# A change to a kernel

A Trainium2 kernel in raw Bass. Each change is traced through the code before it is run; then its result is given, and at the end why.

## The inputs

The reference program's inputs, by name, type and shape:

~~~text
x: float32 [1, 256, 256]
ctx_768: float32 [1, 4096, 192]
mask_1x1xSxS2_bk0: bool [1, 1, 256, 4096]
L0_xattn_ln_gamma: float32 [256]
L0_xattn_ln_beta: float32 [256]
L0_xattn_Wq: float32 [256, 1024]
L0_xattn_Wkv: float32 [192, 2048]
L0_xattn_Wo: float32 [1024, 256]
L0_xattn_bo: float32 [256]
L0_attn_Wqkv_w: float32 [768, 256]
L0_attn_Wqkv_b: float32 [768]
L0_attn_proj: float32 [24, 16]
L0_attn_out_w: float32 [256, 256]
L0_attn_out_b: float32 [256]
L0_ffn_w_q: float32 [2048, 256]
L0_ffn_keys: float32 [8, 64, 2, 128]
L0_ffn_expert_down: float32 [4096, 256]
L0_ffn_expert_up: float32 [4096, 256]
L0_ffn_norm_w: float32 [256]
L1_xattn_Wq: float32 [256, 256]
L1_xattn_bq: float32 [256]
L1_xattn_Wk: float32 [192, 256]
L1_xattn_bk: float32 [256]
L1_xattn_Wv: float32 [192, 256]
L1_xattn_bv: float32 [256]
L1_attn_wq: float32 [256, 256]
L1_attn_bq: float32 [256]
L1_attn_wk: float32 [256, 256]
L1_attn_bk: float32 [256]
L1_attn_wv: float32 [256, 256]
L1_attn_bv: float32 [256]
L1_attn_wo: float32 [256, 256]
L1_attn_bo: float32 [256]
L1_ffn_W_gate_router: float32 [256, 8]
L1_ffn_expert_bias: float32 [8]
L1_ffn_Wg: float32 [8, 256, 192]
L1_ffn_Wu: float32 [8, 256, 192]
L1_ffn_Wd: float32 [8, 192, 256]
L1_ffn_Wg_s: float32 [256, 192]
L1_ffn_Wu_s: float32 [256, 192]
L1_ffn_Wd_s: float32 [192, 256]
~~~

## The kernel

This version passes the check below. Parts that the changes do not touch are left out, as marked.

~~~python
from contextlib import ExitStack
import numpy as np
import concourse.bass as bass
from concourse import mybir
ACT = mybir.ActivationFunctionType
ALU = mybir.AluOpType
AX = mybir.AxisListType
F32 = mybir.dt.float32
BF16 = mybir.dt.bfloat16
U32 = mybir.dt.uint32
I32 = mybir.dt.int32
U8 = mybir.dt.uint8
P = 128
T = 256
TT = T // P
D = 256
DC = D // P
CD = 192
S2 = 4096
BLK = 512
NBLK = S2 // BLK
KT_PER = BLK // P
XH, XD = 16, 64
XP = XH // 2
MASKED = -1e30
LH, LM = 16, 24
EXPERTS = 4096
# ... lines 28 to 33 stand in the diff
REM = FF - P
MOE_ORDER = (0, 1, 9, 2, 3, 10, 4, 5, 11, 6, 7, 12, 13, 8)
RING = (3, 4, 5, 6)
ACCS = ((0, 1), (7, 2))
UNITS = 2 * S2 // 1024
COLUMNS = ["L0_xattn_ln_gamma", "L0_xattn_ln_beta", "L0_ffn_norm_w", "L1_xattn_bq", "L1_attn_bq", "L1_attn_bk"]
EPS, RMS_EPS = 1e-5, 1e-6
SCALE_AND_EPS = [(1 + EPS, EPS * EPS), (1.0, EPS), (1 + RMS_EPS, EPS * RMS_EPS), (1.0, EPS), (1.0, EPS), (1.0, EPS)]
ROWS = ["L0_xattn_bo", "L0_attn_v_b", "L0_attn_out_b", "L1_attn_bv", "L1_attn_bo"]
class Chain:
    def __init__(self, eng, sem):
        self.eng, self.sem, self.n = eng, sem, 0
    def __call__(self, ins):
        self.n += 1
        ins.then_inc(self.sem, 1)
        self.eng.wait_ge(self.sem, self.n)
def build(nc, a, out):
    with ExitStack() as ctx:
        def sb(name, shape, dt=F32):
# ... lines 53 to 59 stand in the diff
        x_res = sb("x_res", [P, TT, D])
        xn = sb("xn", [P, TT, D])
        xnT = sb("xnT", [P, DC, T])
        bn = sb("bn", [P, TT, 6])
        mv = sb("mv", [P, TT, 2])
        rstd = sb("rstd", [P, TT])
        var = sb("var", [P, TT])
        root = sb("root", [P, TT])
        newton = sb("newton", [P, TT])
        columns = sb("columns", [P, len(COLUMNS) * DC])
        rows = sb("rows", [P, len(ROWS) * D])
        def column(name, c):
            k = COLUMNS.index(name) * DC + c
            return columns[:, k:k + 1]
        def row(name):
            k = ROWS.index(name) * D
            return rows[:, k:k + D].unsqueeze(1).to_broadcast([P, TT, D])
        region_a = sb("region_a", [P, 14336])
        region_g = sb("region_g", [P, 8192])
        keys = region_a[:, 0:4096].rearrange("p (m n) -> p m n", m=XP)
# ... lines 80 to 82 left out
        o_acc = region_g[:, 0:2048].rearrange("p (m n) -> p m n", m=XP)
        prob = region_g[:, 2048:4096].rearrange("p (b e k) -> p b e k", b=2, e=2)
        mask_w = region_g[:, 6144:8192]
        oT = region_g[:, 2048:4096].rearrange("p (c n) -> p c n", c=8)
# ... lines 87 to 103 left out
        def part(region, at, size):
            return region[:, at:at + size]
        q2T = part(region_a, 0, 1024).rearrange("p (c n) -> p c n", c=4)
        k2T = part(region_a, 1024, 1024).rearrange("p (c n) -> p c n", c=4)
        q2sq = part(region_a, 2048, 1024).rearrange("p (c n) -> p c n", c=4)
        k2sq = part(region_a, 3072, 1024).rearrange("p (c n) -> p c n", c=4)
        fq = part(region_a, 4096, 1024).rearrange("p (t h m) -> p t h m", t=TT, h=LH)
        fk = part(region_a, 5120, 1024).rearrange("p (t h m) -> p t h m", t=TT, h=LH)
        fqT = part(region_a, 6144, 1024).rearrange("p (c n) -> p c n", c=4)
        fkT = part(region_a, 7168, 1024).rearrange("p (c n) -> p c n", c=4)
        p2 = part(region_a, 8192, 4096).rearrange("p (b g t k) -> p b g t k", b=2, g=4, t=TT)
        p2T = [part(region_a, at, 2048).rearrange("p (g k) -> p g k", g=4) for at in (12288, 2048)]
        mixed = part(region_g, 0, 3072).rearrange("p (b g n) -> p b g n", b=2, g=4)
        v2 = part(region_g, 3072, TT * LH * 32).rearrange("p (t h d) -> p t h d", t=TT, h=LH)
        lin = part(region_g, 4672, TT * D).rearrange("p (t h d) -> p t h d", t=TT, h=LH)
        pvhT = part(region_g, 5184, 2048).rearrange("p (c w n) -> p c w n", c=4, w=2)
        att = part(region_g, 4160, TT * D).rearrange("p (t h d) -> p t h d", t=TT, h=LH)
        att_flat = part(region_g, 4160, TT * D).rearrange("p (t n) -> p t n", t=TT)
        attT = sb("attT", [P, DC, T])
        w_q3 = part(region_d, 0, 4096).rearrange("p (g d) -> p g d", g=2 * EH)
        keysT = part(region_u, 4224, 1024)
        downT = region_d[:, :].rearrange("p (c e) -> p c e", c=DC)
# ... lines 126 to 131 stand in the diff
        iota_h = part(region_a, 6400, GS * P // 2).bitcast(BF16).rearrange("p (l s) -> p l s", s=GS)
        chosen_h = part(region_a, 7424, 5 * P // 2).bitcast(BF16).rearrange("p (k n) -> p k n", k=5)
        rest_w = part(region_a, 7744, P)
        iota = part(region_a, 5120, P)
        chosenT = part(region_a, 5248, 3 * P).rearrange("p (s n) -> p s n", s=3)
        top = part(region_a, 5632, TT * 2 * EH * 8).rearrange("p (t g k) -> p t g k", t=TT, g=2 * EH)
        top_i = part(region_a, 5888, TT * 2 * EH * 8).bitcast(U32).rearrange("p (t g k) -> p t g k", t=TT, g=2 * EH)
        top_f = part(region_a, 6144, TT * 2 * EH * 8).rearrange("p (t g k) -> p t g k", t=TT, g=2 * EH)
        pairs = part(region_a, 0, TT * EH * 64).rearrange("p (t h k) -> p t h k", t=TT, h=EH)
        pick = part(region_a, 1024, 512).rearrange("p (k j) -> p k j", j=8)
        best = part(region_a, 2048, P).rearrange("p (t k) -> p t k", t=TT)
        best_i = part(region_a, 2176, P).bitcast(U32).rearrange("p (t k) -> p t k", t=TT)
        rank_i = part(region_a, 2304, 2 * P).bitcast(U32).rearrange("p (s t k) -> p s t k", s=2, t=TT)
        rank = part(region_a, 2560, 2 * P).rearrange("p (s t k) -> p s t k", s=2, t=TT)
        side = part(region_a, 2816, 2 * P).rearrange("p (s t k) -> p s t k", s=2, t=TT)
        expert = part(region_a, 3072, P).rearrange("p (t k) -> p t k", t=TT)
        expert_i = part(region_a, 3200, P).bitcast(U32).rearrange("p (t k) -> p t k", t=TT)
        split_i = part(region_a, 3328, 2 * P).bitcast(U32).rearrange("p (s t k) -> p s t k", s=2, t=TT)
        chosen = part(region_a, 3584, 3 * P).rearrange("p (s n) -> p s n", s=3)
        wq4 = part(qT_flat, 0, 512).rearrange("p (c n) -> p c n", c=DC)
        wk4T = part(qT_flat, 512, 2 * (CD + 1)).rearrange("p (c n) -> p c n", c=DC)
        wv4a = part(qT_flat, 898, D)
        wv4b = part(qT_flat, 1154, D)[0:CD - P + 1]
        ctxT_a = region_d[:, 0:S2]
        ctxT_b = region_d[:, S2:2 * S2]
        ctx_rows = part(region_a, 8192, S2 // P * CD).rearrange("p (k d) -> p k d", k=S2 // P)
        q4T = part(region_g, 0, 512).rearrange("p (c n) -> p c n", c=DC)
        qk_a = part(region_g, 512, T)
        qk_b = part(region_g, 768, P)
        p4 = part(region_g, 1024, 2048).rearrange("p (b k) -> p b k", b=2)
        p4T = part(region_g, 3072, 2048).rearrange("p (b k) -> p b k", b=2)
        o4 = part(region_g, 5120, TT * CD).rearrange("p (t d) -> p t d", t=TT)
        o4T_a = part(region_g, 5504, T)
        o4T_b = part(region_g, 5760, T)[0:CD - P + 1]
        nm4_half = sb("nm4_half", [P, TT, 2])
        nm4_run = sb("nm4_run", [P, TT])
        q_bk4 = sb("q_bk4", [P, TT])
        shift4 = sb("shift4", [P, TT])
        nm4_new = sb("nm4_new", [P, TT])
        diff4 = sb("diff4", [P, UNITS])
        alpha4 = sb("alpha4", [P, UNITS])
# ... lines 173 to 175 left out
        q5T = part(region_g, 0, 512).rearrange("p (c n) -> p c n", c=DC)
        k5T = part(region_g, 512, 512).rearrange("p (c n) -> p c n", c=DC)
        v5 = part(region_g, 1024, 512).rearrange("p (t n) -> p t n", t=TT)
        s5 = part(region_g, 1536, 512).rearrange("p (t n) -> p t n", t=TT)
        p5 = part(region_g, 2048, 512).rearrange("p (t n) -> p t n", t=TT)
        p5T = part(region_g, 2560, 512)
        keep5 = part(region_g, 6016, 512).rearrange("p (t n) -> p t n", t=TT)
        fill5 = part(region_g, 6528, 512).rearrange("p (t n) -> p t n", t=TT)
# ... lines 184 to 189 left out
        silu6 = part(region_g, 4096, 4 * T).rearrange("p (b n) -> p b n", b=4)
        h6 = part(region_g, 512, FT * T).rearrange("p (m n) -> p m n", m=FT)
# ... lines 192 to 257 left out
        sim_psum, down_psum, gelu_ready, chosen_ready, chosenT_psum = (
            sem(n) for n in ("sim_psum", "down_psum", "gelu_ready", "chosen_ready", "chosenT_psum"))
        hit_ready, hot_ready, mixw_psum, hidden_ready = (
            sem(n) for n in ("hit_ready", "hot_ready", "mixw_psum", "hidden_ready"))
# ... lines 262 to 274 left out
        def refine_rstd(dve, step):
            step(nc.vector.reciprocal(rstd[:, :], root[:, :]))
            step(nc.vector.scalar_tensor_tensor(newton[:, :], var[:, :], -0.5, rstd[:, :], ALU.mult, ALU.mult))
            step(nc.vector.tensor_tensor(newton[:, :], newton[:, :], rstd[:, :], ALU.mult))
            step(nc.vector.scalar_tensor_tensor(rstd[:, :], newton[:, :], 1.5, rstd[:, :], ALU.add, ALU.mult))
# ... lines 280 to 282 left out
        def layer_norm(dve, step, src, dst, after):
# ... lines 284 to 289 left out
            nc.vector.tensor_scalar(var[:, :], mv[:, :, 1], *SCALE_AND_EPS[norms[0]], ALU.mult, ALU.add).then_inc(var_ready, 1)
# ... lines 291 to 293 left out
            for t in range(TT):
                ins = nc.vector.tensor_scalar(dst[:, t], src(t), mv[:, t, 0:1], rstd[:, t:t + 1],
                                              ALU.subtract, ALU.mult)
                ins.then_inc(after, 1)
        def within(b, last):
            return nc.s_assert_within(b, 0, last)
        def kept(t):
            return x_res[:, t]
        def summed(banks):
            return lambda t: bank[banks[t]][:, 0:D]
        def add_residual(banks):
            for t in range(TT):
                nc.tensor.matmul(bank[banks[t]][:, 0:D], lhsT=ident[:, :], rhs=x_res[:, t, :], start=True, stop=False)
        def turn_xn(pe, nth, into, spare=0, spare_bank=7):
            for k in range(spare):
                nc.tensor.transpose(bank[spare_bank][:, k % 4 * P:(k % 4 + 1) * P], ident[:, :], ident[:, :])
            for t in range(TT):
                pe.wait_ge(xn_ready, TT * (nth - 1) + t + 1)
                for c in range(DC):
                    mm = nc.tensor.transpose(into[c][:, t * P:(t + 1) * P],
                                             xn[:, t, c * P:(c + 1) * P], ident[:, :])
                    if t == TT - 1:
                        mm.then_inc(xnT_psum, 1)
        def turn_and_project(pe, nth, src, banks, w, into):
            add_residual(into)
            pe.wait_ge(att_ready, nth)
            for c in range(DC):
                for t in range(TT):
                    mm = nc.tensor.transpose(bank[banks[c]][:, t * P:(t + 1) * P], src[:, t, c * P:(c + 1) * P],
                                             ident[:, :])
# ... lines 324 to 335 left out
        def keep_first(act, nth, banks):
            act.wait_ge(xn_ready, TT * nth - 1)
            nc.scalar.copy(x_res[:, 0], bank[banks[0]][:, 0:D]).then_inc(x_ready, 1)
        def keep_second(banks):
            nc.vector.tensor_copy(x_res[:, 1], bank[banks[1]][:, 0:D]).then_inc(x_ready, 1)
        block = ctx.enter_context(nc.Block())
        @block.sync
        def _(sp):
            sp.dma_start(x_res[:, :, :], a["x"].rearrange("(t p) d -> p t d", p=P)).then_inc(x_in, 16)
            sp.dma_start(ident[:, :], a["ident"]).then_inc(ident_in, 16)
# ... lines 346 to 351 left out
            for k in range(2):
                own, cols = slice(64 * k, 64 * k + 64), slice(1024 * k, 1024 * k + 1024)
                sp.dma_start(wkv[own, 1, cols], a["Wkv"][P:CD, cols]).then_inc(wkv_in, 16)
            sp.wait_ge(range_set, 1)
            first = sp.value_load(rng_i[0:1, 0:1], min_val=0, max_val=NBLK - 1)
            def load_block(b):
                sp.dma_start(ctx_a[:, :], a["ctxT"][0:P, bass.ds(b * BLK, BLK)]).then_inc(ctx_landed, 16)
                for k in range(2):
                    sp.dma_start(ctx_b[64 * k:64 * k + 64, :], a["ctxT"][P:CD, bass.ds(b * BLK, BLK)]
# ... lines 361 to 365 left out
            with sp.Fori(0, n_blocks) as i:
# ... lines 367 to 381 left out
            for c in range(2):
                sp.dma_start(up[:, c * 16:(c + 1) * 16], a["up"].rearrange("(h l) d -> l h d", l=P)[:, c * 16:(c + 1) * 16]
# ... lines 384 to 388 left out
            sp.dma_start(ctx_rows, a["ctx"].rearrange("(k p) d -> p k d", p=P)).then_inc(ctx_rows_in, 16)
            sp.wait_ge(down_psum, ET // 2)
# ... lines 391 to 411 left out
        def _(pe):
# ... lines 413 to 415 left out
            for k in range(14):
                nc.tensor.transpose(bank[3][:, k % 4 * P:(k % 4 + 1) * P], ident[:, :], ident[:, :])
# ... lines 418 to 431 left out
            def keys_and_values(p):
                own, s = slice(p * P, (p + 1) * P), slot_of("kv", p)
                half, k = p // KT_PER, p % KT_PER
                cols = slice(1024 + half * 512, 1024 + half * 512 + 512)
                tile = slice(k * P, (k + 1) * P)
                nc.tensor.matmul(bank[2 * s][:, :], lhsT=wkv[:, 0, own], rhs=ctx_a[:, :], start=True, stop=False)
                nc.tensor.matmul(bank[2 * s + 1][:, :], lhsT=ctx_a[:, tile], rhs=wkv[:, 0, cols],
                                 start=True, stop=False)
                nc.tensor.matmul(bank[2 * s][:, :], lhsT=wkv[0:64, 1, own], rhs=ctx_b[0:64, :],
# ... lines 441 to 449 left out
            def turn(p, t, base16, base32):
                u = 2 * p + t
                for e in range(2):
                    pe.wait_ge(prob_ready, base32 + (2 * u + e + 3))
                    pe.wait_ge((pT_even, pT_odd)[e], base16 + (u + 3))
                    for k in range(KT_PER):
                        mm = nc.tensor.transpose(bank[4 + e][:, k * P:(k + 1) * P],
                                                 prob[:, u % 2, e, k * P:(k + 1) * P], ident[:, :])
                    mm.then_inc(pT_psum, 1)
            def values(p, base8, base16):
# ... lines 460 to 462 left out
                for t in range(TT):
                    nc.tensor.transpose(into[:, T + t * P:T + (t + 1) * P],
                                        alpha[:, m, t].rearrange("p e d -> p (e d)"), ident[:, :])
# ... lines 466 to 475 left out
            with pe.Fori(0, n_blocks) as i:
                base8 = pe.snap(i * 8)
                base16 = pe.snap(i * 16)
                base32 = pe.snap(i * 32)
                base48 = pe.snap(i * 48)
                def scores(p, t):
# ... lines 482 to 490 left out
                    for e in range(2):
                        own = slice(64 * e, 64 * e + 64)
                        mm = nc.tensor.matmul(bank[2 * s + e][:, :], lhsT=qT[own, p, t * P:(t + 1) * P],
                                              rhs=keys[own, p, :], start=True, stop=True)
# ... lines 495 to 514 left out
            for t in range(TT):
                mm = nc.tensor.transpose(bank[0][:, t * P:(t + 1) * P], l_rep[:, t].rearrange("p g k -> p (g k)"),
                                         ident[:, :])
# ... lines 518 to 522 left out
            for j in range(2):
                for g in range(4):
                    own = slice(32 * g, 32 * g + 32)
                    mm = nc.tensor.matmul(bank[g][:, j * T:(j + 1) * T], lhsT=pick_pair[own, j, :], rhs=l_T[own, :],
# ... lines 527 to 563 left out
            def scores2(c):
# ... lines 565 to 568 left out
                for t in range(TT):
                    for g in range(4):
                        mm = nc.tensor.matmul(bank[4 + g][:, t * T:(t + 1) * T],
                                              lhsT=of_head(q2T, g, c, slice(t * P, (t + 1) * P)),
                                              rhs=of_head(k2T, g, c, slice(0, T)), start=True, stop=True)
# ... lines 574 to 589 left out
            def turn2(c, g):
# ... lines 591 to 594 left out
                for j in range(TT):
                    for t in range(TT):
                        mm = nc.tensor.transpose(bank[g % 2][:, (2 * j + t) * P:(2 * j + t + 1) * P],
                                                 p2[:, c % 2, g, t, j * P:(j + 1) * P], ident[:, :])
# ... lines 599 to 601 left out
            def values2(c):
# ... lines 603 to 606 left out
                for j in range(TT):
                    for g in range(4):
                        mm = nc.tensor.matmul(head_rows(c, g, slice(0, T)), lhsT=v2[:, j, 4 * c + g, :],
                                              rhs=p2T[c % 2][:, g, j * T:(j + 1) * T], start=j == 0, stop=j == TT - 1)
                mm.then_inc(pv2_psum, 1)
            def products(c):
# ... lines 613 to 616 left out
                for j, cols in ((0, slice(0, T)), (1, slice(P, T))):
                    for g in range(4):
                        mm = nc.tensor.matmul(bank[4 + g][:, j * T:j * T + T - j * P],
                                              lhsT=of_head(fkT, g, c, slice(j * P, (j + 1) * P)),
# ... lines 621 to 623 left out
            def mixed_values(c):
                pe.wait_ge(mix_ready, 4 * (c + 1))
                for g in range(4):
                    nc.tensor.matmul(head_rows(c, g, slice(T, 2 * T)), lhsT=v2[:, 0, 4 * c + g, :],
                                     rhs=mixed[:, c % 2, g, 0:T], start=True, stop=False)
                for g in range(4):
                    mm = nc.tensor.matmul(head_rows(c, g, slice(T + P, 2 * T)), lhsT=v2[:, 1, 4 * c + g, :],
                                          rhs=mixed[:, c % 2, g, T:T + P], start=False, stop=True)
                mm.then_inc(hv_psum, 1)
            def turn_features(f, first):
                for c in range(4):
                    for t in range(TT):
                        mm = nc.tensor.transpose(bank[first + c // 2][:, (c % 2) * T + t * P:(c % 2) * T + (t + 1) * P],
                                                 f[:, t, 4 * c:4 * c + 4, :].rearrange("p h m -> p (h m)"), ident[:, :])
                    if c % 2:
                        mm.then_inc(fT_psum, 1)
            def turn_back(c):
                pe.wait_ge(pvhT_ready, c + 1)
                for w in range(2):
                    for t in range(TT):
                        dst = bank[4 + 2 * w + t][:, c * P:(c + 1) * P] if c < 3 else bank[w][:, t * P:(t + 1) * P]
                        mm = nc.tensor.transpose(dst, pvhT[:, c, w, t * P:(t + 1) * P], ident[:, :])
# ... lines 646 to 680 left out
            for k in range(10):
                nc.tensor.transpose(bank[2][:, k % 4 * P:(k % 4 + 1) * P], ident[:, :], ident[:, :])
# ... lines 683 to 686 left out
            pe.wait_ge(x_ready, 3)
            for t in range(TT):
                for half in range(2):
                    for c in range(DC):
                        mm = nc.tensor.matmul(bank[2 + 2 * t + half][:, :], lhsT=xnT[:, c, t * P:(t + 1) * P],
                                              rhs=w_sim[:, c, half * 512:(half + 1) * 512],
                                              start=c == 0, stop=c == DC - 1)
                    mm.then_inc(sim_psum, 1)
            pe.wait_ge(experts_in, 32)
            for e in range(ET):
                b = e // 2
                if e % 2 == 0 and b >= 4:
                    pe.wait_ge(gelu_ready, b - 3)
                for c in range(DC):
                    mm = nc.tensor.matmul(bank[(6, 7, 0, 1)[b % 4]][:, (e % 2) * T:(e % 2 + 1) * T],
                                          lhsT=downT[:, c, e * P:(e + 1) * P], rhs=xnT[:, c, :],
                                          start=c == 0, stop=c == DC - 1)
                if e % 2:
                    mm.then_inc(down_psum, 1)
# ... lines 706 to 736 stand in the diff
            pe.wait_ge(xnT_ready, 8)
            pe.wait_ge(x_ready, 5)
            for m in range(DC):
                for c in range(DC):
                    mm = nc.tensor.matmul(bank[2][:, m * T:(m + 1) * T], lhsT=wq4[:, c, m * P:(m + 1) * P],
                                          rhs=xnT[:, c, :], start=c == 0, stop=c == DC - 1)
            mm.then_inc(q4_psum, 1)
            pe.wait_ge(q4_ready, 2)
            for c in range(DC):
                mm = nc.tensor.matmul(bank[3][:, 0:T], lhsT=wk4T[:, c, 0:P], rhs=q4T[:, c, :],
                                      start=c == 0, stop=c == DC - 1)
            mm.then_inc(qk4_psum, 1)
            for c in range(DC):
                for t in range(TT):
                    mm = nc.tensor.matmul(bank[4][64 * t:64 * t + 64, 0:P], lhsT=wk4T[:, c, P:CD],
                                          rhs=q4T[:, c, t * P:(t + 1) * P], start=c == 0, stop=c == DC - 1)
            mm.then_inc(qk4_psum, 1)
            for t in range(TT):
                for c in range(DC):
# ... lines 756 to 762 left out
            def keys4(i, half):
                return slice(i * 1024 + half * 512, i * 1024 + half * 512 + 512)
# ... lines 765 to 770 left out
            def scores4_b(i, half, t):
                own = slice(64 * t, 64 * t + 64)
                return nc.tensor.matmul(bank[2 * t + half][:, :], lhsT=qk_b[own, :], rhs=ctxT_b[own, keys4(i, half)],
                                        start=False, stop=True)
            def turn4(u):
                for half in range(2):
# ... lines 777 to 779 left out
                    for k in range(4):
                        mm = nc.tensor.transpose(bank[4 + half][:, k * P:(k + 1) * P],
                                                 p4[:, u % 2, half * 512 + k * P:half * 512 + (k + 1) * P], ident[:, :])
# ... lines 783 to 813 left out
            for t in range(TT):
                mm = nc.tensor.transpose(bank[0][:, t * P:(t + 1) * P], o4[:, t, 0:P], ident[:, :])
            mm.then_inc(o4T_psum, 1)
            for t in range(TT):
                mm = nc.tensor.transpose(bank[1][0:CD - P, t * P:(t + 1) * P], o4[:, t, P:CD], ident[:, :])
# ... lines 819 to 847 left out
            for t in range(TT):
                pe.wait_ge(p5_ready, t + 1)
                for j in range(TT):
                    mm = nc.tensor.transpose(bank[0][:, (2 * t + j) * P:(2 * t + j + 1) * P], p5[:, t, j * P:(j + 1) * P],
                                             ident[:, :])
# ... lines 853 to 873 left out
            def gate_and_up(n):
# ... lines 875 to 878 left out
                for w, at in ((wg6, 0), (wu6, T)):
                    for c in range(DC):
                        mm = nc.tensor.matmul(bank[b][0:size, at:at + T], lhsT=w[:, c, m * P:m * P + size],
                                              rhs=xnT[:, c, :], start=c == 0, stop=c == DC - 1)
                mm.then_inc(up6_psum, 1)
            def down_pair(j):
# ... lines 885 to 889 left out
                for t in range(TT):
                    tokens, into = slice(t * P, (t + 1) * P), slice(t * D, (t + 1) * D)
# ... lines 892 to 894 left out
                    for k in range(2):
                        own = slice(REM * k, REM * k + REM)
                        mm = nc.tensor.matmul(bank[ACCS[j % 2][k]][:, into], lhsT=h6[own, 9 + j, tokens],
                                              rhs=wd6[own, 9 + j, :], start=False, stop=True)
# ... lines 899 to 913 left out
        def _(act):
# ... lines 915 to 932 left out
            with act.Fori(0, n_blocks) as i:
                base8 = act.snap(i * 8)
                base16 = act.snap(i * 16)
                base32 = act.snap(i * 32)
# ... lines 937 to 939 left out
                def exps(p, t):
# ... lines 941 to 949 left out
                    nc.scalar.activation(alpha[:, p, t], m_diff[:, p, t, :].unsqueeze(2).to_broadcast([P, 2, XD]), ACT.Exp
# ... lines 951 to 992 left out
            def exps2(c, g):
                h = 4 * c + g
                act.wait_ge(s2_ready, h + 1)
                for t in range(TT):
                    own = p2[:, c % 2, g, t, :]
                    ins = nc.scalar.activation(own, own, ACT.Exp, scale=-1.0, bias=nm2[:, t, h:h + 1],
# ... lines 999 to 1040 left out
            for b in range(ET // 2):
                act.wait_ge(down_psum, b + 1)
                nc.scalar.activation(hidden[:, 2 * b:2 * b + 2, :],
# ... lines 1044 to 1106 left out
        def _(dve):
# ... lines 1108 to 1123 left out
            def find_range():
# ... lines 1125 to 1129 left out
                step(nc.vector.tensor_tensor(ends.rearrange("p (k b) -> p k b", k=2),
                                             counted.unsqueeze(1).to_broadcast([1, 2, NBLK]),
                                             blk_ends[:, :].rearrange("p (k b) -> p k b", k=2), ALU.mult))
# ... lines 1133 to 1135 left out
                step(nc.vector.tensor_scalar(rng[:, 3 * NBLK + 4:3 * NBLK + 5], minus_n, -1.0, 1.0, ALU.mult, ALU.max))
# ... lines 1137 to 1143 left out
            step(nc.vector.tensor_tensor(is_row[:, :], is_row[:, :], any_q[:, :], ALU.mult))
# ... lines 1145 to 1149 left out
            def add_sums(p, base8, base16):
                m, nth = p % XP, base8 + (p + 3)
                dve.wait_ge(alpha_ready, base16 + (2 * p + 6))
                nc.vector.tensor_tensor(l_run[:, m], l_run[:, m], alpha[:, m, :, :, 0], ALU.mult).then_inc(l_scaled, 1)
                dve.wait_ge(l_scaled, nth)
                nc.vector.tensor_tensor(l_run[:, m], l_run[:, m], l_blk[:, m], ALU.add).then_inc(l_added, 1)
            def add_values(p, base8):
                m, nth, turned = p % XP, base8 + (p + 3), bank[6 + p % 2]
                dve.wait_ge(o_psum, nth)
                nc.vector.tensor_tensor(o_acc[:, m, :], o_acc[:, m, :], turned[:, T:2 * T], ALU.mult
                                        ).then_inc(o_scaled, 1)
                dve.wait_ge(o_scaled, nth)
                nc.vector.tensor_tensor(o_acc[:, m, :], o_acc[:, m, :], turned[:, 0:T], ALU.add).then_inc(o_added, 1)
            with dve.Fori(0, n_blocks) as i:
                base8 = dve.snap(i * 8)
                base16 = dve.snap(i * 16)
                base32 = dve.snap(i * 32)
                at = within(first + i, NBLK - 1) * BLK
                nc.vector.tensor_scalar(bias_h[:, :, :], mask_b[:, :, bass.ds(at, BLK)], -1.0, -MASKED,
                                        ALU.add, ALU.mult).then_inc(bias_ready, 1)
# ... lines 1170 to 1211 left out
            for t in range(TT):
                ins = nc.vector.tensor_scalar(l_rep[:, t, :, 0:2 * XP].rearrange("p g (m e) -> p g m e", m=XP),
                                              l_run[:, :, t, :].unsqueeze(1).to_broadcast([P, 4, XP, 2]),
                                              is_row[:, t:t + 1], None, ALU.mult)
# ... lines 1216 to 1218 left out
            def scale_output(p):
                dve.wait_ge(recip_psum, 1)
                nc.vector.tensor_tensor(oT[:, p, :], o_acc[:, p, :], bank[p % 4][:, p // 4 * T:(p // 4 + 1) * T], ALU.mult
# ... lines 1222 to 1241 left out
            step(nc.vector.tensor_scalar(qk_bias[:, 0:8], qk_bias[:, 0:8], 0.5, None, ALU.mult))
            dve.wait_ge(xnT_psum, 4)
            nc.vector.tensor_copy(xnT[:, 1, :], bank[1][:, 0:T]).then_inc(xnT_ready, 1)
            for m in range(4):
                dve.wait_ge(qk2_psum, 1 + m // 2)
                nc.vector.tensor_scalar(q2T[:, m, :], bank[2 + m // 2][:, (m % 2) * T:(m % 2 + 1) * T], 0.5,
                                        qk_bias[:, m:m + 1], ALU.mult, ALU.add).then_inc(q2_ready, 1)
            dve.wait_ge(q2_ready, 4)
            nc.vector.tensor_tensor(q2sq, q2T, q2T, ALU.mult).then_inc(q2_ready, 1)
# ... lines 1251 to 1272 left out
            def mix(c):
                if c >= 2:
                    dve.wait_ge(hv_psum, c - 1)
                for g in range(4):
                    dve.wait_ge(mix_psum, 4 * c + g + 1)
                    nc.vector.tensor_tensor(mixed[:, c % 2, g, :], bank[4 + g][:, 0:T + P], mixT, ALU.mult
# ... lines 1279 to 1281 left out
            for t in range(TT):
                dve.wait_ge(fq_psum, t + 1)
                step(nc.vector.tensor_reduce(q_ls[:, t, :], features(2 + t), AX.X, ALU.max))
                nc.vector.tensor_tensor(fq[:, t, :, 0:LM], features(2 + t),
                                        q_ls[:, t, :].unsqueeze(2).to_broadcast([P, LH, LM]), ALU.subtract
# ... lines 1287 to 1293 left out
            for t in range(TT):
                nc.vector.tensor_tensor(fk[:, t, :, 0:LM], features(t),
                                        k_stab[:, :].unsqueeze(2).to_broadcast([P, LH, LM]), ALU.subtract
# ... lines 1297 to 1317 left out
            nc.vector.tensor_tensor(stat[:, 1], stat[:, 1], sum2[:, :, :], ALU.mult)
# ... lines 1319 to 1323 left out
            def normalise(parts):
                for own, local, glob in parts:
                    nc.vector.tensor_tensor(att[own], local[..., 0:16], spread(3, own), ALU.mult)
                for own, local, glob in parts:
                    ins = nc.vector.tensor_scalar(stat[:, 2][own], glob[..., 16], 1e-24, None, ALU.max)
                step(ins)
                for own, local, glob in parts:
                    ins = nc.vector.tensor_tensor(stat[:, 2][own], stat[:, 2][own], stat[:, 1][own], ALU.add)
                step(ins)
                for own, local, glob in parts:
                    ins = nc.vector.reciprocal(stat[:, 2][own], stat[:, 2][own])
                step(ins)
                for own, local, glob in parts:
                    ins = nc.vector.tensor_tensor(lin[own], glob[..., 0:16], spread(2, own), ALU.mult)
                step(ins)
                for own, local, glob in parts:
                    ins = nc.vector.tensor_tensor(att[own], att[own], lin[own], ALU.add)
                return ins
            def spread(k, own):
                x = stat[:, k][own]
                return x.unsqueeze(len(x.shape)).to_broadcast([*x.shape, 16])
            dve.wait_ge(turned_psum, 3)
            normalise([((slice(None), t, slice(0, 12)), head(4 + t, 12), head(6 + t, 12)) for t in range(TT)])
            dve.wait_ge(turned_psum, 4)
            ins = normalise([((slice(None), slice(None), slice(12, LH)), both(0), both(1))])
# ... lines 1349 to 1355 left out
            nc.vector.tensor_scalar(xnT[:, 1, :], bank[1][:, 0:T], column("L0_ffn_norm_w", 1), None, ALU.mult
                                    ).then_inc(xnT_ready, 1)
            dve.wait_ge(iota_in, 16)
            nc.vector.tensor_copy(iota_h, iota.unsqueeze(2).to_broadcast([P, P, GS]))
# ... lines 1360 to 1362 left out
                    sims = [bank[2 + 2 * t + half][:, k * NK:(k + 1) * NK] for k in range(EH)]
                    for k in range(EH):
                        ins = nc.vector.max(top[:, t, half * EH + k, :], sims[k])
                    step(ins)
                    for k in range(EH):
                        ins = nc.vector.max_index(top_i[:, t, half * EH + k, :], top[:, t, half * EH + k, :], sims[k])
            step(ins)
            nc.vector.tensor_copy(top_f, top_i)
            sided = top.rearrange("p t (h s) k -> p t h s k", s=2)
            for t in range(TT):
                ins = nc.vector.tensor_tensor(pairs[:, t].rearrange("p h (a b) -> p h a b", a=8),
                                              sided[:, t, :, 0, :].unsqueeze(3).to_broadcast([P, EH, 8, 8]),
                                              sided[:, t, :, 1, :].unsqueeze(2).to_broadcast([P, EH, 8, 8]), ALU.add)
            step(ins)
            for t in range(TT):
                for h in range(EH):
                    ins = nc.vector.max(best[:, t, h * 8:(h + 1) * 8], pairs[:, t, h, :])
            step(ins)
            for t in range(TT):
                for h in range(EH):
                    ins = nc.vector.max_index(best_i[:, t, h * 8:(h + 1) * 8], best[:, t, h * 8:(h + 1) * 8],
                                              pairs[:, t, h, :])
            step(ins)
            nc.vector.tensor_scalar(chosen[:, 2, :], best.rearrange("p t k -> p (t k)"), 0.0, None, ALU.max
                                    ).then_inc(chosen_ready, 1)
            nc.vector.tensor_scalar(rank_i[:, 0], best_i, 3, None, ALU.logical_shift_right)
            step(nc.vector.tensor_scalar(rank_i[:, 1], best_i, 7, None, ALU.bitwise_and))
            step(nc.vector.tensor_copy(rank, rank_i))
            for k in range(2):
                for t in range(TT):
                    step(nc.vector.tensor_tensor(pick, rank[:, k, t, :].unsqueeze(2).to_broadcast([P, 64, 8]),
                                                 iota[:, 0:8].unsqueeze(1).to_broadcast([P, 64, 8]), ALU.is_equal))
                    keys = top_f[:, t].rearrange("p (h s) k -> p h s k", s=2)[:, :, k, :]
                    picked = pick.rearrange("p (h k) j -> p h k j", h=EH)
                    step(nc.vector.tensor_tensor(picked, picked, keys.unsqueeze(2).to_broadcast([P, EH, 8, 8]),
                                                 ALU.mult))
                    step(nc.vector.tensor_reduce(side[:, k, t, :], pick, AX.X, ALU.add))
            step(nc.vector.scalar_tensor_tensor(expert, side[:, 0], float(NK), side[:, 1], ALU.mult, ALU.add))
            step(nc.vector.tensor_copy(expert_i, expert))
            nc.vector.tensor_scalar(split_i[:, 0], expert_i, P - 1, None, ALU.bitwise_and)
            step(nc.vector.tensor_scalar(split_i[:, 1], expert_i, 7, None, ALU.logical_shift_right))
            for k in range(2):
                nc.vector.tensor_copy(chosen[:, k, :], split_i[:, k].rearrange("p t k -> p (t k)")
                                      ).then_inc(chosen_ready, 1)
            dve.wait_ge(chosenT_psum, 1)
            step(nc.vector.tensor_copy(chosenT, bank[2][:, 0:3 * P].rearrange("p (s n) -> p s n", s=3)))
            for k in range(2):
                nc.vector.memset(stat[:, k, 0, 1:2], 0.0).then_inc(hidden_ready, 1)
            nc.vector.tensor_copy(chosen_h[:, 0:2], chosenT[:, 0:2])
            step(nc.vector.tensor_copy(chosen_h[:, 2], chosenT[:, 2]))
            step(nc.vector.tensor_tensor(rest_w, chosenT[:, 2], chosen_h[:, 2], ALU.subtract))
            step(nc.vector.tensor_copy(chosen_h[:, 3], rest_w))
            step(nc.vector.tensor_tensor(chosen_h[:, 4], rest_w, chosen_h[:, 3], ALU.subtract))
            def one_hots(g, n, at):
                def over(k, size):
                    return chosen_h[:, k, bass.ds(at, GS)].unsqueeze(1).to_broadcast([P, size, GS])
# ... lines 1419 to 1445 stand in the diff
            nc.vector.memset(o4T_b[CD - P:CD - P + 1], 1.0).then_inc(ones4_set, 1)
            nc.vector.memset(nm4_run[:, :], 3e38)
            nc.vector.memset(l4[:, :], 0.0)
            step(nc.vector.memset(o4, 0.0))
            dve.wait_ge(xnT_psum, 8)
            nc.vector.tensor_copy(xnT[:, 1, :], bank[1][:, 0:T]).then_inc(xnT_ready, 1)
            dve.wait_ge(q4_psum, 1)
            for m in range(DC):
                nc.vector.tensor_scalar(q4T[:, m, :], bank[2][:, m * T:(m + 1) * T], column("L1_xattn_bq", m), None,
                                        ALU.add).then_inc(q4_ready, 1)
            dve.wait_ge(qk4_psum, 2)
            nc.vector.tensor_copy(qk_b, bank[4][:, 0:P]).then_inc(qk4_ready, 1)
            dve.wait_ge(qk4_psum, 3)
            step(nc.vector.tensor_copy(q_bk4[:, :], bank[5][:, 0:TT]))
            def maxima4(u):
                t = u % TT
                dve.wait_ge(s4_psum, u + 1)
                for half in range(2):
                    ins = nc.vector.tensor_reduce(nm4_half[:, t, half:half + 1], bank[2 * (u % 2) + half][:, :], AX.X,
# ... lines 1465 to 1480 left out
            def add_values4(u):
# ... lines 1482 to 1484 left out
                nc.vector.scalar_tensor_tensor(o4[:, t, :], o4[:, t, :], alpha4[:, u:u + 1], bank[6 + u % 2][:, 0:CD],
                                               ALU.mult, ALU.add).then_inc(o4_added, 1)
            def add_sums4(u):
                t = u % TT
                dve.wait_ge(alpha4_ready, u + 1)
                step(nc.vector.scalar_tensor_tensor(l4[:, t:t + 1], l4[:, t:t + 1], alpha4[:, u:u + 1],
                                                    sum4[:, u, 0:1], ALU.mult, ALU.add))
# ... lines 1492 to 1507 left out
            for t in range(TT):
                nc.vector.tensor_scalar(o4[:, t, :], o4[:, t, :], l4[:, t:t + 1], None, ALU.mult).then_inc(o4_normed, 1)
# ... lines 1510 to 1517 left out
            for m in range(DC):
                nc.vector.tensor_scalar(q5T[:, m, :], bank[3][:, m * T:(m + 1) * T], column("L1_attn_bq", m),
                                        D ** -0.5, ALU.add, ALU.mult).then_inc(qkv5_ready, 1)
# ... lines 1521 to 1524 left out
            for t in range(TT):
                dve.wait_ge(s5_psum, t + 1)
                step(nc.vector.tensor_tensor(s5[:, t], bank[6 + t][:, 0:T], keep5[:, t], ALU.mult))
# ... lines 1528 to 1534 left out
            for t in range(TT):
                ins = nc.vector.tensor_scalar(att_flat[:, t], bank[1][:, t * D:(t + 1) * D], l4[:, t:t + 1], None, ALU.mult)
# ... lines 1537 to 1549 left out
            step(nc.vector.tensor_tensor(biased, score, ebias6.unsqueeze(1).to_broadcast([P, TT, MOE]), ALU.add))
# ... lines 1551 to 1564 left out
            step(nc.vector.tensor_tensor(chosen1, chosen1, score, ALU.mult))
# ... lines 1566 to 1568 left out
            for t in range(TT):
                ins = nc.vector.tensor_scalar(weight[:, t], chosen1[:, t], r6_s[:, t:t + 1], None, ALU.mult)
            step(ins)
            def gated(n):
# ... lines 1573 to 1575 left out
                nc.vector.tensor_tensor(h6[0:size, m, :], bank[RING[n % 4]][0:size, T:2 * T], silu6[0:size, n % 4, :],
                                        ALU.mult).then_inc(h6_ready, 1)
            def add_pair(j):
                dve.wait_ge(down6_psum, j + 1)
                for t in range(TT):
                    ins = nc.vector.scalar_tensor_tensor(x_res[:, t], bank[ACCS[j % 2][0]][:, t * D:(t + 1) * D],
                                                         weight[:, t, 2 * j:2 * j + 1], x_res[:, t],
                                                         ALU.mult, ALU.add)
                step(ins)
                for t in range(TT):
                    ins = nc.vector.scalar_tensor_tensor(x_res[:, t], bank[ACCS[j % 2][1]][:, t * D:(t + 1) * D],
                                                         weight[:, t, 2 * j + 1:2 * j + 2], x_res[:, t],
                                                         ALU.mult, ALU.add)
# ... lines 1589 to 1599 left out
        def _(pool):
# ... lines 1601 to 1605 left out
            nc.gpsimd.partition_all_reduce(k_stab[:, :], k_max[:, :], P, bass.bass_isa.ReduceOp.max
# ... lines 1607 to 1611 left out
def laid_out(i):
# ... lines 1613 to 1625 left out
    a = {
# ... lines 1627 to 1636 left out
        "downT": np.ascontiguousarray(f["L0_ffn_expert_down"].T), "up": f["L0_ffn_expert_up"],
        "ctx": f["ctx_768"][0], "wq4": f["L1_xattn_Wq"],
# ... lines 1639 to 1650 left out
        "ident": np.eye(P, dtype=np.float32),
# ... lines 1652 to 1668 left out
~~~

## The check

Each version is built for the chip and then run in the instruction-level simulator with its race detector on. The run must end, and the outputs must be finite and agree with the reference within bounds. A version can fail by a data race, a semaphore race, a deadlock, NaN or inf, wrong values, a read of memory that it has not written, or a refusal by the build. The simulator fills memory that was never written with NaN and refuses most reads of bytes that still belong to an earlier tile.

## Change 1, to the kernel above

~~~diff
--- before.py
+++ after.py
@@ -28,6 +28,8 @@
 ET = EXPERTS // P
 EH, NK = 8, 64
 GS = 16
+HALF = P // GS // 2
+BESIDE = 7
 FF, MOE = 192, 8
 FALL = (MOE + 1) * FF
 FT = (FALL + P - 1) // P
@@ -53,7 +55,8 @@
             return ctx.enter_context(nc.sbuf_tensor(name, shape, dt))
         def sem(name):
             return ctx.enter_context(nc.semaphore(name))
-        bank = [ctx.enter_context(nc.psum_tensor(f"bank{i}", [P, 512], F32)) for i in range(8)]
+        banks = ctx.enter_context(nc.psum_tensor("bank", [P, 8, 512], F32))
+        bank = [banks[:, i, :] for i in range(8)]
         ident = sb("ident", [P, P])
         turns = sb("turns", [P, XH])
         ones = sb("ones", [P, P])
@@ -126,6 +129,7 @@
         up = region_u[:, :].rearrange("p (h d) -> p h d", h=ET)
         w_sim = sb("w_sim", [P, DC, 2 * EH * NK])
         hidden = region_g[:, :].rearrange("p (h t) -> p h t", h=ET)
+        hidden_sh = region_g[:, :].rearrange("p (h t s n) -> p t s h n", h=ET, t=TT, s=2)
         hot_lo = part(region_a, 0, GS * P).bitcast(BF16).rearrange("p (b l s) -> p b l s", b=2, s=GS)
         hot_hi = part(region_a, 2048, 3 * GS * ET).bitcast(BF16).rearrange("p (b w h s) -> p b w h s", b=2, w=3, s=GS)
         hit_hi = part(region_a, 4096, GS * ET).bitcast(BF16).rearrange("p (b h s) -> p b h s", b=2, s=GS)
@@ -706,31 +710,49 @@
                 if e == ET - 7:
                     pe.wait_ge(chosen_ready, 3)
                     for k in range(3):
-                        mm = nc.tensor.transpose(bank[2][:, k * P:(k + 1) * P], chosen[:, k, :], ident[:, :])
+                        for t in range(TT):
+                            for s in range(2):
+                                own = slice(64 * s, 64 * s + 64)
+                                mm = nc.tensor.transpose(bank[2][0:64, k * P + 64 * t:k * P + 64 * t + 64],
+                                                         chosen[own, k, 64 * t:64 * t + 64], ident[own, own])
                     mm.then_inc(chosenT_psum, 1)
             pe.wait_ge(gelu_ready, ET // 2 - 2)
             add_residual((6, 7))
-            with pe.Fori(0, P // GS // 2) as i:
+            def up_rows(t, e, last):
+                return nc.tensor.matmul(bank[6 + t][:, 0:D], lhsT=hidden[:, e, t * P:(t + 1) * P],
+                                        rhs=up[:, e, :], start=False, stop=last)
+            def mix_weights(g, n, each):
+                pe.wait_ge(hot_ready, n)
+                pe.wait_ge(hidden_ready, n)
+                for s in range(GS):
+                    for w in range(3):
+                        for k in range(2):
+                            own = slice(64 * k, 64 * k + 64)
+                            mm = nc.tensor.matmul(
+                                bank[2 + 2 * g + k][:, :].rearrange("p (h s) -> p h s", h=ET)[:, :, s],
+                                lhsT=hot_lo[own, g, :, s], rhs=hot_hi[own, g, w, :, s], start=w == 0, stop=w == 2)
+                            if s == GS - 1 and w == 2:
+                                mm.then_inc(mixw_psum, 1)
+                    each(s)
+            def nothing(s):
+                pass
+            with pe.Fori(0, HALF // 2) as i:
                 two = pe.snap(i * 2)
                 for g in range(2):
-                    pe.wait_ge(hot_ready, two + (g + 1))
-                    pe.wait_ge(hidden_ready, two + (g + 1))
-                    for s in range(GS):
-                        for w in range(3):
-                            for t in range(TT):
-                                own = slice(64 * t, 64 * t + 64)
-                                mm = nc.tensor.matmul(
-                                    bank[2 + 2 * g + t][:, :].rearrange("p (h s) -> p h s", h=ET)[:, :, s],
-                                    lhsT=hot_lo[own, g, :, s], rhs=hot_hi[own, g, w, :, s], start=w == 0, stop=w == 2)
-                                if s == GS - 1 and w == 2:
-                                    mm.then_inc(mixw_psum, 1)
+                    mix_weights(g, two + (g + 1), nothing)
             pe.wait_ge(gelu_ready, ET // 2)
-            pe.wait_ge(hidden_ready, 2 + P // GS)
+            pe.wait_ge(hidden_ready, 2 + HALF)
             pe.wait_ge(up_in, 32)
-            for t in range(TT):
-                for e in range(ET):
-                    mm = nc.tensor.matmul(bank[6 + t][:, 0:D], lhsT=hidden[:, e, t * P:(t + 1) * P],
-                                          rhs=up[:, e, :], start=False, stop=e == ET - 1)
+            for q in range(HALF):
+                def one_of_first_half(s):
+                    if s % 2 == 1 and s // 2 < BESIDE:
+                        up_rows(0, q * BESIDE + s // 2, False)
+                mix_weights(q % 2, HALF + q + 1, one_of_first_half)
+            for e in range(HALF * BESIDE, ET):
+                up_rows(0, e, e == ET - 1)
+            pe.wait_ge(hidden_ready, 2 + 2 * HALF)
+            for e in range(ET):
+                mm = up_rows(1, e, e == ET - 1)
             mm.then_inc(y_psum, 1)
             turn_xn(pe, 4, (bank[0], bank[1]), spare=26, spare_bank=5)
             pe.wait_ge(late_w_in, 128)
@@ -1419,27 +1441,22 @@
                 nc.vector.tensor_tensor(hit_hi[:, g], iota_h[:, 0:ET], over(1, ET), ALU.is_equal).then_inc(hit_ready, 1)
                 nc.vector.tensor_tensor(hot_lo[:, g], iota_h, over(0, P), ALU.is_equal)
                 dve.wait_ge(hit_ready, n)
-                for w in range(3):
-                    ins = nc.vector.tensor_tensor(hot_hi[:, g, w], hit_hi[:, g], over(2 + w, ET), ALU.mult)
-                ins.then_inc(hot_ready, 1)
-            def weigh(g, n, at):
-                dve.wait_ge(mixw_psum, n + n)
-                for t in range(TT):
-                    own = hidden[:, :, bass.ds(at + t * P, GS)]
-                    ins = nc.vector.tensor_tensor(own, bank[2 + 2 * g + t][:, :].rearrange("p (h s) -> p h s", h=ET),
-                                                  own, ALU.mult)
-                ins.then_inc(hidden_ready, 1)
+                nc.vector.tensor_tensor(hot_hi[:, g], hit_hi[:, g].unsqueeze(1).to_broadcast([P, 3, ET, GS]),
+                                        chosen_h[:, 2:5, bass.ds(at, GS)].unsqueeze(2).to_broadcast([P, 3, ET, GS]),
+                                        ALU.mult).then_inc(hot_ready, 1)
+            def weigh(n):
+                dve.wait_ge(mixw_psum, 2 * n + 2)
+                t, at, b = n // HALF, n % HALF * GS, 2 + 2 * (n % 2)
+                own = hidden_sh[:, t, :, :, at:at + GS]
+                nc.vector.tensor_tensor(own, banks[:, b:b + 2, :].rearrange("p k (h s) -> p k h s", h=ET),
+                                        own, ALU.mult).then_inc(hidden_ready, 1)
             one_hots(0, 1, 0)
+            one_hots(1, 2, GS)
             dve.wait_ge(gelu_ready, ET // 2)
-            with dve.Fori(0, P // GS // 2 - 1) as i:
-                two, at = dve.snap(i * 2), dve.snap(i * (2 * GS))
-                one_hots(1, two + 2, at + GS)
-                weigh(0, two + 1, at)
-                one_hots(0, two + 3, at + 2 * GS)
-                weigh(1, two + 2, at + GS)
-            one_hots(1, P // GS, P - GS)
-            weigh(0, P // GS - 1, P - 2 * GS)
-            weigh(1, P // GS, P - GS)
+            for n in range(2 * HALF):
+                weigh(n)
+                if n + 2 < 2 * HALF:
+                    one_hots(n % 2, n + 3, (n + 2) * GS)
             dve.wait_ge(y_psum, 3)
             layer_norm(dve, step, summed((6, 7)), xn, after=xn_ready)
             keep_second((6, 7))
~~~

### Trace

1. The diff, in order.
 - Constants: `HALF` = 128/16/2 = 4, `BESIDE` = 7; GS stays 16 and ET is 4096/128 = 32.
 - PSUM: eight tensors become one `banks` [128, 8, 512], and `bank[i]` becomes a view of it.
 - `hidden_sh`: a view of `region_g` as p t s h n.
 - PE, `chosenT_psum` block: three 128×128 transposes become twelve 64×64 ones into bank 2.
 - PE mixing: `up_rows`, `mix_weights` (banks 2 to 5; `hot_ready`, `hidden_ready`, `mixw_psum`), a loop of `HALF // 2`, then an unrolled half with `up_rows(0, ...)` between the groups, then `up_rows(1, ...)` (banks 6, 7).
 - DVE: one broadcast multiply for `hot_hi`; `weigh(n)` as one instruction over two banks; an unrolled loop of 8.

2. PSUM allocation. 8 × 512 × 4 bytes = 16384 bytes per partition, exactly the PSUM size and the same total as before. `banks[:, i, :]` starts at byte 2048·i, so each view is one bank. A matmul into `bank[2][:, ...]` stays inside one bank.

3. The `hidden_sh` layout. "p (h t s n) -> p t s h n" with h=32, t=2, s=2 gives n = 8192/128 = 64. The element offset is 256h + 128t + 64s + n. Thus s is the half of a token tile and n is the token within that half. This must match what the weights carry.

4. The meaning of a group. Before, `chosenT` had 64t + kk on partitions (tile t, choice kk) and the 128 tokens of a tile on columns. `weigh(n)` now uses `t, at = n // HALF, n % HALF * GS`, and banks b and b+1 go to s = 0 and s = 1. Those banks are filled in `mix_weights` from `own = slice(64 * k, 64 * k + 64)` of `hot_lo` and `hot_hi`. Partitions 0:64 of `chosen_h` must therefore hold choices of tokens 0..63 of a tile, and partitions 64:128 those of tokens 64..127. Columns must be 64t + n; group n at column 16n gives tile 0 for n = 0..3 and tile 1 for n = 4..7. This column mapping is consistent.

5. Do the transposes produce this? The source is `chosen[own, k, 64 * t:64 * t + 64]`: tokens 64s..64s+63 on partitions, choices of tile t on columns. The output is choices on partitions and tokens on columns, at `bank[2][0:64, k * P + 64 * t:k * P + 64 * t + 64]`.
 - k=0, t=0, s=0: partitions 0:64, columns 0:64, tokens 0..63.
 - k=0, t=0, s=1: partitions 0:64, columns 0:64, tokens 64..127.
 - k=2, t=1, s=0 and s=1: both partitions 0:64, columns 320:384.
 The destination does not contain s. Every s=1 transpose lands on the bytes of its s=0 partner, and partitions 64:128 receive nothing. Step 4 needs s=1 there, so the suspicion follows through to a fault.

6. What is in partitions 64:128 of bank 2? `chosenT` is copied from `bank[2][:, 0:3 * P]`, all 128 partitions. The last printed writer of the upper half is the similarity matmul `bank[2 + 2 * t + half][:, :]` with t=0, half=0, over 128 partitions and 512 columns. These are finite scores, so this is not a read of unwritten memory.

7. Consequence in values. In the upper partitions `chosen_h[:, 0:2]` holds scores instead of integer indices. Equality with `iota_h` is then almost always false, so `hot_lo` and `hit_hi` are zero or arbitrary, and `hot_hi` is zero times a finite number. No NaN arises. The odd bank gives about zero weight, so tokens 64..127 of each tile lose their expert output. The even bank gives tokens 0..63 the experts chosen by tokens 64..127. The result stays finite and is wrong in every token.

8. Do the paired transposes also conflict? Their inputs start at partitions 0 and 64, so they are different row tiles, writing one bank and the same quadrants with no wait between them. The Trainium skill (PSUM) states that two TensorE writes from different row tiles of one tiling mode into one bank × quadrant raise PSUM_COLLISION. The TensorE page also says matmuls start and complete in program order. Whether the simulator's detector models row tiles is not shown by the printed code, so a reported race remains possible.

9. Legality of the transposes. Starts 0 and 64 are valid tile positions, `ident[own, own]` is a 64×64 identity on the same partitions as its partner, and output and input are fp32. This closes.

10. `hot_ready` and one-hot reuse. `one_hots(0, 1, 0)` and `one_hots(1, 2, GS)` run first; after `weigh(n)` comes `one_hots(n % 2, n + 3, (n + 2) * GS)`. For n=0 the slot 0 rewrite follows a wait for `mixw_psum` ≥ 2, and each `mix_weights` increments it twice, so group 0 has been consumed. For n=5: g=1, count 8, column 112, the last. Eight increments meet waits 1..8. `hit_ready` also runs 1..8 before each `hot_hi` multiply. The broadcasts [P,3,32,16] have three free dimensions, and `chosen_h[:, 2:5]` supplies planes 2, 3, 4 as before.

11. Reuse of banks 2 to 5. Two memsets put `hidden_ready` at 2 after the `chosenT` copy. Group 3 (g=0) waits for 3, which is `weigh(0)`; group 5 waits for 5, `weigh(2)`; group 8 waits for 8, `weigh(5)`, which read banks 4 and 5. `weigh(7)` waits for 16. No cycle: group 5 needs `one_hots(0, 5, 64)`, issued after `weigh(2)`, which needs only group 2 (counted from 0).

12. `hidden` reads beside writes. PE waits for 2 + 4 = 6, so `weigh(0..3)` have finished tile 0. `up_rows(0, ...)` reads tokens 0..127 while `weigh(4..7)` write 128..255: disjoint. Tile 1 rows follow the wait for 10. Odd s from 1 to 13 give rows 0..6 per q, 28 in all, then 28..31; each of 32 rows appears once. Bank 6 is opened by `add_residual`, and the mixing starts clear bits only in banks 2 to 5.

13. `weigh` operands: one PSUM input and one SBUF input, output fp32 in SBUF, three free dimensions each of 2, 32, 16. The dimension order k, h, s matches s, h, n. This is legal, and PE writes the other pair of banks meanwhile.

14. Weighing. The pipelining closes in steps 10 to 13. The certain fault is in step 5: the destination `bank[2][0:64, ...]` drops the first token half and leaves the upper partitions with old scores. It gives finite wrong values on every schedule. The race of step 8 from the same line is the main alternative, if the detector judges row tiles. The forecast is a mismatch with the reference.

Verdict before the run: it gives wrong values (chance of passing: 4 in 100).

### Result

The version failed with a data race.

~~~text
PsumBankConflict: PSUM bank conflict (core 0): PE WRITE(bank) and the earlier PE WRITE(bank) both use PSUM bank 2, partitions 0-31, and nothing orders them: the earlier instruction is PE instruction #1057 and engine PE is only synchronized with PE instructions through #1040. PSUM collision: two Tensor Engine matmuls from different row tiles (stationary operands at SBUF partitions 0 and 64, tiling mode 64x128) write the same PSUM bank quadrant (partitions 0-63 and 0-63) without ordering. The PE array runs different row tiles of one tiling mode concurrently; on trn2 this is NRT error 1004 (PSUM_COLLISION) at 4 or more fp32 columns per matmul and silently wrong sums at 1-2 columns.
Prior Instruction I-1387 :  PE Matmult wait:S[chosen_ready]>=3 out=[dt.float32@bank_set+1024:[[4096, 64], [1, 64]]] in=[dt.float32@ident_set:[[128, 64], [1, 64]], dt.float32@region_a_set+3584:[[14336, 64], [1, 64]]] start_tensor_calc=True stop_tensor_calc=True is_transpose=True tile_size=(64, 64) tile_position=(0, 0) 
Current Instruction I-1388 :  PE Matmult out=[dt.float32@bank_set+1024:[[4096, 64], [1, 64]]] in=[dt.float32@ident_set+8256:[[128, 64], [1, 64]], dt.float32@region_a_set+921088:[[14336, 64], [1, 64]]] start_tensor_calc=True stop_tensor_calc=True is_transpose=True tile_size=(64, 64) tile_position=(64, 0) 
~~~

## Why change 1 failed

Another version passed the same check. Against the failing version:

~~~diff
--- before.py
+++ after.py
@@ -151,7 +151,7 @@
         expert = part(region_a, 3072, P).rearrange("p (t k) -> p t k", t=TT)
         expert_i = part(region_a, 3200, P).bitcast(U32).rearrange("p (t k) -> p t k", t=TT)
         split_i = part(region_a, 3328, 2 * P).bitcast(U32).rearrange("p (s t k) -> p s t k", s=2, t=TT)
-        chosen = part(region_a, 3584, 3 * P).rearrange("p (s n) -> p s n", s=3)
+        chosen = part(region_a, 3584, 6 * P).rearrange("p (s t c n) -> p s t c n", s=3, t=TT, c=2)
         wq4 = part(qT_flat, 0, 512).rearrange("p (c n) -> p c n", c=DC)
         wk4T = part(qT_flat, 512, 2 * (CD + 1)).rearrange("p (c n) -> p c n", c=DC)
         wv4a = part(qT_flat, 898, D)
@@ -711,10 +711,8 @@
                     pe.wait_ge(chosen_ready, 3)
                     for k in range(3):
                         for t in range(TT):
-                            for s in range(2):
-                                own = slice(64 * s, 64 * s + 64)
-                                mm = nc.tensor.transpose(bank[2][0:64, k * P + 64 * t:k * P + 64 * t + 64],
-                                                         chosen[own, k, 64 * t:64 * t + 64], ident[own, own])
+                            mm = nc.tensor.transpose(bank[2 + t][:, k * P:(k + 1) * P],
+                                                     chosen[:, k, t].rearrange("p c n -> p (c n)"), ident[:, :])
                     mm.then_inc(chosenT_psum, 1)
             pe.wait_ge(gelu_ready, ET // 2 - 2)
             add_residual((6, 7))
@@ -1405,7 +1403,7 @@
                     ins = nc.vector.max_index(best_i[:, t, h * 8:(h + 1) * 8], best[:, t, h * 8:(h + 1) * 8],
                                               pairs[:, t, h, :])
             step(ins)
-            nc.vector.tensor_scalar(chosen[:, 2, :], best.rearrange("p t k -> p (t k)"), 0.0, None, ALU.max
+            nc.vector.tensor_scalar(chosen[:, 2], best.unsqueeze(2).to_broadcast([P, TT, 2, 64]), 0.0, None, ALU.max
                                     ).then_inc(chosen_ready, 1)
             nc.vector.tensor_scalar(rank_i[:, 0], best_i, 3, None, ALU.logical_shift_right)
             step(nc.vector.tensor_scalar(rank_i[:, 1], best_i, 7, None, ALU.bitwise_and))
@@ -1424,10 +1422,14 @@
             nc.vector.tensor_scalar(split_i[:, 0], expert_i, P - 1, None, ALU.bitwise_and)
             step(nc.vector.tensor_scalar(split_i[:, 1], expert_i, 7, None, ALU.logical_shift_right))
             for k in range(2):
-                nc.vector.tensor_copy(chosen[:, k, :], split_i[:, k].rearrange("p t k -> p (t k)")
+                nc.vector.tensor_copy(chosen[:, k], split_i[:, k].unsqueeze(2).to_broadcast([P, TT, 2, 64])
                                       ).then_inc(chosen_ready, 1)
             dve.wait_ge(chosenT_psum, 1)
-            step(nc.vector.tensor_copy(chosenT, bank[2][:, 0:3 * P].rearrange("p (s n) -> p s n", s=3)))
+            for k in range(2):
+                own = slice(64 * k, 64 * k + 64)
+                turned = banks[own, 2:4, 0:3 * P].rearrange("p t (s c n) -> p s t c n", s=3, c=2)[:, :, :, k, :]
+                ins = nc.vector.tensor_copy(chosenT[own].rearrange("p s (t n) -> p s t n", t=TT), turned)
+            step(ins)
             for k in range(2):
                 nc.vector.memset(stat[:, k, 0, 1:2], 0.0).then_inc(hidden_ready, 1)
             nc.vector.tensor_copy(chosen_h[:, 0:2], chosenT[:, 0:2])
~~~

The message names I-1387 and I-1388, the first pair of `for s in range(2)` with k=0, t=0. Both write `bank_set+1024`, which is bank 2 (2 × 512), columns 0:64, partitions 0-63. The destination `bank[2][0:64, k * P + 64 * t:k * P + 64 * t + 64]` has no `s`. The input `chosen[own, ...]` with `ident[own, own]` starts at partition 0, then at 64, so the tile positions are (0, 0) and (64, 0): two row tiles, one bank quadrant, no wait between them. The deciding rule is in the message and on the Trainium skill's PSUM page, which says software must keep row tiles apart. The old kernel transposed `chosen[:, k, :]` over all 128 partitions, a single row tile.

The repair duplicates each token's choices along `c` in `chosen`, transposes full 128×128 blocks with `ident[:, :]` into `bank[2 + t]`, and lets the copies `banks[own, 2:4, ...]` pick the token half k for partitions 64k on. These transposes no longer use two row tiles, so the conflict is cured, and both partition halves get their choices. The matmuls in `mix_weights` still use row tiles at 0 and 64, but those write different banks.

A chip would be harmed: the skill page measures error 1004 at four or more fp32 columns for such matmul writes, and these write 64. The page does not say whether transposes were among the writes measured, so for them this is an inference.

The trace in hindsight. Step 8 found the exact pair and the rule, but left it as "a reported race remains possible", and step 14 ranked the values first because the detector's reach was "not shown". The page gives the collision as an error for writes from different row tiles of one tiling mode into one bank × quadrant, at four or more fp32 columns, and the check lists a race detector; the collision occurs at the transposes, before any output is compared. Setting the TensorE page's program-order completion against it was no defence, since the PSUM page names row tiles as the exception software must guard.

Steps 5 to 7 hold as a second fault: `s` is missing from the destination, and partitions 64:128 of bank 2 keep old scores. Its wrong values were not run, as the race stopped the version first; the passing version does not have it. Step 7's "tokens 0..63 the experts chosen by tokens 64..127" assumes the second write wins. Step 12 and the other closing steps agree with the passing run.

To carry over. When a full transpose or matmul is split into pieces whose inputs start at different partitions, check that no two pieces from different row tiles of one tiling mode write one PSUM bank quadrant without a wait or an explicit drain between them, and count this ahead of any value error later in the kernel.
